# A change to a kernel

A Trainium2 kernel in Tile for eight cores. Each change is traced through the code before it is run; then its result is given, and at the end why.

## The inputs

From the reference program:

~~~python
kernel_name = 'mk_recurrent_d1_jaxref_r8_7c90e2'
~~~

The reference program's inputs, by name, type and shape, before any split over the cores:

~~~text
L0_attn_x: bfloat16 [4, 1024, 256]
L0_attn_q_w: bfloat16 [256, 256]
L0_attn_q_b: bfloat16 [256]
L0_attn_k_w: bfloat16 [256, 256]
L0_attn_k_b: bfloat16 [256]
L0_attn_v_w: bfloat16 [256, 256]
L0_attn_v_b: bfloat16 [256]
L0_attn_o_w: bfloat16 [256, 256]
L0_attn_o_b: bfloat16 [256]
L0_ffn_gate_w: bfloat16 [256, 8]
L0_ffn_fc1_w: bfloat16 [8, 256, 256]
L0_ffn_fc1_b: bfloat16 [8, 256]
L0_ffn_fc2_w: bfloat16 [8, 256, 256]
L0_ffn_fc2_b: bfloat16 [8, 256]
L0_ffn_alpha: bfloat16 [8]
~~~

## The kernel

This version passes the check below.

~~~python
from contextlib import ExitStack
import concourse.bass as bass
from concourse import mybir
F32 = mybir.dt.float32
BF16 = mybir.dt.bfloat16
U32 = mybir.dt.uint32
ACTF = mybir.ActivationFunctionType
ALU = mybir.AluOpType
ENG = mybir.EngineType
SHIFT = 38.0
EPS = 1e-5
def input_shard_spec():
    return {"L0_attn_x": (("core_a", "core_b"), None, None)}
def kernel(tc, ins, outs):
    nc = tc.nc
    out = outs[0]
    x = ins["L0_attn_x"]
    with ExitStack() as st:
        st.enter_context(nc.allow_low_precision(reason="bf16 operands, fp32 accumulation"))
        st.enter_context(nc.allow_non_contiguous_dma(reason="small bias loads"))
        sb = st.enter_context(tc.sbuf_pool(name="sb", bufs=1))
        wk = st.enter_context(tc.sbuf_pool(name="wk", bufs=2))
        lnp = st.enter_context(tc.sbuf_pool(name="lnp", bufs=4))
        pb = st.enter_context(tc.sbuf_pool(name="pb", bufs=5))
        big = st.enter_context(tc.psum_pool(name="big", bufs=3))
        sm = st.enter_context(tc.psum_pool(name="sm", bufs=1))
        dram = st.enter_context(tc.tile_pool(name="dr", bufs=1, space=bass.MemoryType.DRAM))
        st.enter_context(tc.manual_schedule(
            engines={ENG.PE, ENG.Activation, ENG.DVE, ENG.Pool, ENG.SP}))
        xr = x[0].rearrange("(j p) d -> p j d", p=128)
        xa = sb.tile([128, 8, 256], BF16, name="xa")
        wnat = {n: sb.tile([128, 2, 256], BF16, name=f"w{n}n") for n in "qkvo"}
        qraw = sb.tile([1, 4, 4, 16], BF16, name="qraw")
        kraw = sb.tile([1, 4, 4, 16], BF16, name="kraw")
        vcol = sb.tile([128, 2], BF16, name="vcol")
        obraw = sb.tile([1, 256], BF16, name="obraw")
        qA = sb.tile([128, 4, 4, 32], BF16, name="qA")
        kA = sb.tile([128, 4, 4, 32], BF16, name="kA")
        qR = sb.tile([128, 128], BF16, name="qR")
        kR = sb.tile([128, 128], BF16, name="kR")
        gwt = sb.tile([128, 2, 8], BF16, name="gwt")
        f1 = sb.tile([128, 8, 2, 256], BF16, name="f1")
        f2 = sb.tile([128, 8, 2, 256], BF16, name="f2")
        fb1 = sb.tile([128, 8, 2], BF16, name="fb1")
        alp = sb.tile([128, 8], BF16, name="alp")
        def load_x(eng, t):
            js = slice(2 * t, 2 * t + 2)
            eng.dma_start(out=xa[:, js, :], in_=xr[:, js, :])
        def load_w(eng, n):
            eng.dma_start(
                out=wnat[n][:],
                in_=ins[f"L0_attn_{n}_w"][:, :].rearrange("(c p) d -> p c d", p=128),
            )
        def load_f(eng, t_, n, e):
            eng.dma_start(
                out=t_[:, e : e + 4],
                in_=ins[f"L0_ffn_{n}_w"][e : e + 4].rearrange("e (c p) i -> p e c i", p=128),
            )
        epst = sb.tile([128, 1], F32, name="epst")
        nc.vector.memset(epst[:], EPS)
        dum = sb.tile([128, 1], F32, name="dum")
        nc.scalar.activation(out=dum[:], in_=epst[:], func=ACTF.Sqrt, bias=epst[:])
        load_x(nc.sync, 0)
        load_w(nc.sync, "q")
        load_x(nc.sync, 1)
        load_w(nc.sync, "k")
        nc.sync.dma_start(
            out=qraw[:], in_=ins["L0_attn_q_b"][:].rearrange("(o t g d) -> o t g d", o=1, t=4, g=4)
        )
        nc.sync.dma_start(
            out=kraw[:], in_=ins["L0_attn_k_b"][:].rearrange("(o t g d) -> o t g d", o=1, t=4, g=4)
        )
        load_x(nc.sync, 2)
        load_x(nc.sync, 3)
        load_w(nc.sync, "v")
        nc.sync.dma_start(
            out=gwt[:], in_=ins["L0_ffn_gate_w"][:, :].rearrange("(c p) e -> p c e", p=128)
        )
        def iota(ap, pat, base=0, cm=0):
            nc.gpsimd.iota(ap, pat, base=base, channel_multiplier=cm,
                           allow_small_or_imprecise_dtypes=True)
        pidx = sb.tile([128, 1], F32, name="pidx")
        idc = sb.tile([128, 128], F32, name="idc")
        jlo = sb.tile([128, 128], F32, name="jlo")
        irow = sb.tile([33, 128], F32, name="irow")
        thr = sb.tile([128, 1], F32, name="thr")
        par = sb.tile([128, 8], F32, name="par")
        mhalf = sb.tile([128, 4], F32, name="mhalf")
        hsrc = sb.tile([128, 2], F32, name="hsrc")
        wqT = sb.tile([128, 2, 16, 32], BF16, name="wqT")
        wkT = sb.tile([128, 2, 16, 32], BF16, name="wkT")
        VA = sb.tile([128, 8, 16, 32], BF16, name="VA")
        ones = sb.tile([128, 128], BF16, name="ones")
        cmb = sb.tile([128, 4, 32], BF16, name="cmb")
        cT = sb.tile([128, 4, 128], BF16, name="cT")
        fb2 = sb.tile([128, 256], BF16, name="fb2")
        obr = sb.tile([128, 256], BF16, name="obr")
        ident = sb.tile([128, 128], BF16, name="ident")
        hv = sb.tile([128, 1], F32, name="hv")
        perm = sb.tile([128, 128], BF16, name="perm")
        mA = sb.tile([128, 2, 128], BF16, name="mA")
        mB = sb.tile([128, 2, 64], BF16, name="mB")
        iota(pidx[:], [[0, 1]], cm=1)
        iota(idc[:], [[1, 128]])
        iota(jlo[:, 0:64], [[2, 64]])
        iota(jlo[:, 64:128], [[2, 64]], base=1)
        nc.gpsimd.memset(wqT[:], 0.0)
        nc.vector.memset(hsrc[:, 0:1], 0.0)
        nc.vector.memset(hsrc[:, 1:2], 1.0)
        nc.vector.memset(mhalf[:], -0.5)
        warmt = sb.tile([128, 512], BF16, name="warmt")
        nc.vector.memset(warmt[:], 0.0)
        nc.vector.memset(qA[:], 0.0)
        nc.vector.memset(kA[:], 0.0)
        nc.vector.memset(qR[:], 0.0)
        nc.vector.memset(kR[:], 0.0)
        nc.vector.memset(qR[0:1, :], 1.0)
        nc.vector.memset(kR[0:1, :], 1.0)
        nc.vector.memset(qA[0:1, :, :, 0:1], 1.0)
        nc.vector.memset(qA[0:1, :, :, 18:19], 1.0)
        nc.vector.memset(qA[32:33, :, :, 17:18], 1.0)
        nc.vector.memset(kA[0:1, :, :, 17:18], 1.0)
        nc.vector.memset(kA[0:1, :, :, 18:19], -SHIFT)
        nc.vector.memset(kA[32:33, :, :, 0:1], -1.0)
        nc.vector.tensor_scalar(out=ident[:], in0=idc[:], scalar1=pidx[:], scalar2=None,
                                op0=ALU.is_equal)
        iota(irow[:], [[2, 128]])
        nc.gpsimd.memset(wkT[:], 0.0)
        nc.gpsimd.memset(VA[:, :, :, 0:1], 1.0)
        nc.gpsimd.memset(VA[:, :, :, 17:32], 0.0)
        for g in range(4):
            iota(thr[32 * g : 32 * g + 32, :], [[0, 1]], cm=4)
        iota(par[:], [[1, 8]])
        nc.gpsimd.memset(ones[:], 1.0)
        nc.gpsimd.memset(cmb[:], 0.0)
        nc.gpsimd.memset(cT[:], 0.0)
        nc.gpsimd.memset(fb2[:], 0.0)
        nc.gpsimd.memset(obr[:], 0.0)
        every = sb.tile([128, 4, 8, 256], BF16, name="every")
        cc = st.enter_context(
            tc.collective(replica_groups=[list(range(8))], shared_outs=[every[:]], sems=3)
        )
        pid = nc.partition_id()
        h = pid % 2
        xo = sb.tile([128, 4, 256], BF16, name="xo")
        xor = x[0].rearrange("(t p h) d -> h p t d", t=4, p=128, h=2)
        nc.sync.dma_start(out=xo[:], in_=xor[bass.ds(h, 1)][0])
        load_f(nc.sync, f1, "fc1", 0)
        nc.sync.dma_start(out=vcol[:], in_=ins["L0_attn_v_b"][:].rearrange("(c p) -> p c", p=128))
        nc.sync.dma_start(out=obraw[:], in_=ins["L0_attn_o_b"][:].partition_broadcast(1))
        nc.sync.dma_start(
            out=fb1[:], in_=ins["L0_ffn_fc1_b"][:, :].rearrange("e (c p) -> p e c", p=128)
        )
        load_f(nc.sync, f1, "fc1", 4)
        nc.sync.dma_start(out=alp[:], in_=ins["L0_ffn_alpha"][:].partition_broadcast(128))
        load_w(nc.sync, "o")
        nc.sync.dma_start(out=fb2[0:8, :], in_=ins["L0_ffn_fc2_b"][:, :])
        load_f(nc.sync, f2, "fc2", 0)
        load_f(nc.sync, f2, "fc2", 4)
        def c_perm():
            nc.vector.tensor_copy(out=hv[:], in_=hsrc[:, bass.ds(h, 1)])
            nc.vector.tensor_scalar(out=jlo[:, 0:64], in0=jlo[:, 0:64], scalar1=hv[:],
                                    scalar2=None, op0=ALU.add)
            nc.vector.tensor_scalar(out=jlo[:, 64:128], in0=jlo[:, 64:128], scalar1=hv[:],
                                    scalar2=None, op0=ALU.subtract)
            nc.vector.tensor_scalar(out=perm[:], in0=jlo[:], scalar1=pidx[:], scalar2=None,
                                    op0=ALU.is_equal)
        def c_rows():
            nc.vector.tensor_copy(out=qR[32:33, :], in_=jlo[32:33, :])
            nc.vector.tensor_scalar(out=kR[32:33, :], in0=irow[32:33, :], scalar1=hv[32:33, :],
                                    scalar2=None, op0=ALU.add)
            nc.vector.tensor_copy(out=qA[0:1, :, :, 1:17], in_=qraw[:])
            nc.vector.tensor_scalar(out=kA[0:1, :, :, 1:17], in0=kraw[:], scalar1=0.25,
                                    scalar2=None, op0=ALU.mult)
        def mask_consts():
            for b in range(2):
                thb = sb.tile([128, 1], F32, name=f"thb{b}")
                nc.vector.tensor_scalar(out=thb[:], in0=thr[:], scalar1=2.0 * b, scalar2=hv[:],
                                        op0=ALU.add, op1=ALU.add)
                nc.vector.tensor_scalar(out=mB[:, b, :], in0=jlo[:, 0:64], scalar1=thb[:],
                                        scalar2=None, op0=ALU.is_equal)
                nc.vector.tensor_scalar(out=mA[:, b, :], in0=jlo[:], scalar1=thb[:],
                                        scalar2=-1.0e30, op0=ALU.is_gt, op1=ALU.mult)
        CQ = sb.tile([128, 4, 128], F32, name="CQ")
        CK = sb.tile([128, 4, 128], F32, name="CK")
        def cq_ck():
            for A, r, C, tag in ((qA, qR, CQ, "mm"), (kA, kR, CK, "oacc")):
                cp = sm.tile([128, 4, 128], F32, name=tag, tag=tag)
                for T in range(4):
                    nc.tensor.matmul(out=cp[:, T, :], lhsT=A[:, T].rearrange("o g d -> o (g d)"),
                                     rhs=r[:], start=True, stop=True)
                nc.scalar.activation(out=C[:], in_=cp[:], func=ACTF.Copy)
        wvT = sb.tile([128, 2, 256], BF16, name="wvT")
        woT = sb.tile([128, 2, 256], BF16, name="woT")
        def wtrans(n):
            tag = "mm" if n in "qo" else "oacc"
            ps = sm.tile([128, 2, 256], BF16, name=tag, tag=tag)
            for oc in range(2):
                for kc in range(2):
                    nc.tensor.transpose(
                        out=ps[:, kc, oc * 128 : (oc + 1) * 128],
                        in_=wnat[n][:, oc, kc * 128 : (kc + 1) * 128],
                        identity=ident[:],
                    )
            return ps
        def wev(n, ps):
            if n in "qk":
                nc.scalar.activation(
                    out=(wqT if n == "q" else wkT)[:, :, :, 1:17],
                    in_=ps[:].rearrange("p c (h d) -> p c h d", d=16),
                    func=ACTF.Copy, scale=1.0 if n == "q" else 0.25,
                )
            else:
                nc.scalar.activation(out=(wvT if n == "v" else woT)[:], in_=ps[:], func=ACTF.Copy)
        def fold_bias():
            bp = sm.tile([1, 256], F32, name="mm", tag="mm")
            for kc in range(2):
                nc.tensor.matmul(out=bp[:], lhsT=vcol[:, kc : kc + 1], rhs=woT[:, kc, :],
                                 start=kc == 0, stop=kc == 1)
            nc.vector.tensor_tensor(out=obr[0:1, :], in0=bp[:], in1=obraw[:], op=ALU.add)
        xn = sb.tile([128, 8, 256], BF16, name="xn")
        xnT = sb.tile([128, 2, 8, 128], BF16, name="xnT")
        QT = sb.tile([128, 4, 8, 128], BF16, name="QT")
        KT = sb.tile([128, 4, 4, 128], BF16, name="KT")
        lnb = {}
        def ln_stats(t):
            st6 = lnp.tile([128, 2, 6], F32, name="st6")
            mv = lnp.tile([128, 2, 2], F32, name="mv")
            rs = lnp.tile([128, 2], F32, name="rs")
            for i in range(2):
                nc.vector.bn_stats(out=st6[:, i, :], in_=xa[:, 2 * t + i, :])
            for i in range(2):
                nc.vector.bn_aggr(out=mv[:, i, :], in_=st6[:, i, :])
            nc.scalar.activation(out=rs[:], in_=mv[:, :, 1], func=ACTF.Sqrt, bias=epst[:])
            lnb[t] = (mv, rs)
        def ln_apply(t):
            mv, rs = lnb[t]
            nc.vector.reciprocal(out=rs[:], in_=rs[:])
            for i in range(2):
                nc.vector.tensor_scalar(
                    out=xn[:, 2 * t + i, :], in0=xa[:, 2 * t + i, :], scalar1=mv[:, i, 0:1],
                    scalar2=rs[:, i : i + 1], op0=ALU.subtract, op1=ALU.mult,
                )
        def trans(t):
            ps = big.tile([128, 2, 2, 128], F32, name="big", tag="big")
            for kc in range(2):
                for i in range(2):
                    nc.tensor.matmul(
                        out=ps[:, kc, i, :], lhsT=xn[:, 2 * t + i, kc * 128 : (kc + 1) * 128],
                        rhs=perm[:], start=True, stop=True,
                    )
            nc.scalar.activation(out=xnT[:, :, 2 * t : 2 * t + 2, :], in_=ps[:], func=ACTF.Copy)
        qps = {}
        kvs = {}
        def q_mm(t):
            qp = qps[t] = big.tile([128, 4, 256], F32, name="big", tag="big")
            for T in range(4):
                for kc in range(2):
                    nc.tensor.matmul(
                        out=qp[:, T, :], lhsT=wqT[:, kc, 4 * T : 4 * T + 4, :],
                        rhs=xnT[:, kc, 2 * t : 2 * t + 2, :], start=kc == 0, stop=kc == 1,
                    )
        def q_ev(t):
            nc.vector.tensor_tensor(
                out=QT[:, :, 2 * t : 2 * t + 2, :],
                in0=qps[t][:].rearrange("p t (j c) -> p t j c", j=2),
                in1=CQ[:].unsqueeze(2).to_broadcast([128, 4, 2, 128]), op=ALU.add)
        def kv_mm(t):
            kv = kvs[t] = big.tile([128, 2, 512], F32, name="big", tag="big")
            kp = kv[:, 0].rearrange("p (t c) -> p t c", t=4)
            for T in range(4):
                for kc in range(2):
                    nc.tensor.matmul(
                        out=kp[:, T, :], lhsT=wkT[:, kc, 4 * T : 4 * T + 4, :],
                        rhs=xnT[:, kc, 2 * t : 2 * t + 2, 0:64], start=kc == 0, stop=kc == 1,
                    )
            vp = kv[:, 1].rearrange("p (j c) -> p j c", j=2)
            for i in range(2):
                for kc in range(2):
                    nc.tensor.matmul(
                        out=vp[:, i, :], lhsT=xnT[:, kc, 2 * t + i, :], rhs=wvT[:, kc, :],
                        start=kc == 0, stop=kc == 1,
                    )
        def k_ev(t):
            nc.vector.tensor_tensor(
                out=KT[:, :, t, :], in0=kvs[t][:, 0].rearrange("p (t c) -> p t c", t=4),
                in1=CK[:], op=ALU.add)
        def v_ev(t):
            nc.scalar.activation(
                out=VA[:, 2 * t : 2 * t + 2, :, 1:17],
                in_=kvs[t][:, 1].rearrange("p (j h d) -> p j h d", j=2, d=16), func=ACTF.Copy)
        def warm(n):
            wp = big.tile([128, 2, 512], F32, name="big", tag="big")
            for i in range(n):
                nc.tensor.matmul(out=wp[:, 0, :], lhsT=warmt[:, 0:128], rhs=warmt[:],
                                 start=True, stop=True)
        xoT = sb.tile([128, 2, 512], BF16, name="xoT")
        G = sb.tile([128, 8, 512], BF16, name="G")
        fb1f = sb.tile([128, 8, 2], F32, name="fb1f")
        def router_pe():
            ps = big.tile([128, 2, 512], F32, name="big", tag="big")
            for kc in range(2):
                for J in range(8):
                    nc.tensor.matmul(
                        out=ps[:, kc, 64 * J : 64 * J + 64],
                        lhsT=xa[:, J, kc * 128 : (kc + 1) * 128], rhs=perm[:, 0:64],
                        start=True, stop=True)
            nc.scalar.activation(out=xoT[:], in_=ps[:], func=ACTF.Copy)
        def router_lg():
            lgp = sm.tile([128, 5, 8], F32, name="mm", tag="mm")
            for t in range(4):
                for kc in range(2):
                    nc.tensor.matmul(out=lgp[:, t, :], lhsT=xoT[:, kc, 128 * t : 128 * t + 128],
                                     rhs=gwt[:, kc, :], start=kc == 0, stop=kc == 1)
            for kc in range(2):
                nc.tensor.matmul(out=lgp[:, 4, :], lhsT=ones[:], rhs=gwt[:, kc, :],
                                 start=kc == 0, stop=kc == 1)
            return lgp
        def fb1c():
            nc.vector.tensor_copy(out=fb1f[:], in_=fb1[:])
        def router_stats():
            st2 = sb.tile([128, 4, 6], F32, name="st2")
            mv2 = sb.tile([128, 4, 2], F32, name="mv2")
            rs2 = sb.tile([128, 4], F32, name="rs2")
            for t in range(4):
                nc.vector.bn_stats(out=st2[:, t, :], in_=xo[:, t, :])
            for t in range(4):
                nc.vector.bn_aggr(out=mv2[:, t, :], in_=st2[:, t, :])
            nc.vector.tensor_scalar(out=rs2[:], in0=mv2[:, :, 1], scalar1=EPS, scalar2=None,
                                    op0=ALU.add)
            nc.gpsimd.tensor_tensor(out=rs2[:], in0=rs2[:], in1=mhalf[:], op=ALU.pow)
            return mv2, rs2
        def router_dve(lgp, rst):
            mv2, rs2 = rst
            gs = sb.tile([128, 8], F32, name="gs")
            nc.vector.tensor_copy(out=gs[:], in_=lgp[:, 4, :])
            lg = sb.tile([128, 4, 8], F32, name="lg")
            nmg = sb.tile([128, 4, 8], F32, name="nmg")
            bc = [128, 4, 8]
            nc.gpsimd.tensor_tensor(out=nmg[:], in0=gs[:].unsqueeze(1).to_broadcast(bc),
                                    in1=mv2[:, :, 0:1].to_broadcast(bc), op=ALU.mult)
            nc.vector.tensor_tensor(out=lg[:], in0=lgp[:, 0:4, :], in1=nmg[:], op=ALU.subtract)
            return lg, rs2, bc
        def router_dve1(r):
            lg, rs2, bc = r
            nc.vector.tensor_tensor(out=lg[:], in0=lg[:],
                                    in1=rs2[:].unsqueeze(2).to_broadcast(bc), op=ALU.mult)
            mx = sb.tile([128, 4, 8], F32, name="mx")
            mi = sb.tile([128, 4, 8], U32, name="mi")
            for t in range(4):
                nc.vector.max(out=mx[:, t, :], in_=lg[:, t, :])
            for t in range(4):
                nc.vector.max_index(out=mi[:, t, :], in_max=mx[:, t, :], in_values=lg[:, t, :])
            mif = sb.tile([128, 4, 2], F32, name="mif")
            nc.vector.tensor_copy(out=mif[:], in_=mi[:, :, 0:2])
            dl = sb.tile([128, 4], F32, name="dl")
            ex = sb.tile([128, 4], F32, name="ex")
            w12 = sb.tile([128, 4, 2], F32, name="w12")
            nc.gpsimd.tensor_tensor(out=dl[:], in0=mx[:, :, 1], in1=mx[:, :, 0], op=ALU.subtract)
            oh = sb.tile([128, 4, 2, 8], F32, name="oh")
            bc4 = [128, 4, 2, 8]
            nc.vector.tensor_tensor(
                out=oh[:], in0=par[:].unsqueeze(1).unsqueeze(1).to_broadcast(bc4),
                in1=mif[:].unsqueeze(3).to_broadcast(bc4), op=ALU.is_equal)
            return lg, oh, dl, ex, w12, bc, bc4
        def router_exp(r):
            nc.scalar.activation(out=r[3][:], in_=r[2][:], func=ACTF.Tanh, scale=0.5)
        def router_dve2(r):
            lg, oh, dl, ex, w12, bc, bc4 = r
            for k in range(2):
                nc.gpsimd.tensor_scalar(out=w12[:, :, k], in0=ex[:], scalar1=k - 0.5, scalar2=0.5,
                                        op0=ALU.mult, op1=ALU.add)
            nc.gpsimd.tensor_tensor(out=oh[:], in0=oh[:],
                                    in1=w12[:].unsqueeze(3).to_broadcast(bc4), op=ALU.mult)
            nc.gpsimd.tensor_tensor(out=lg[:], in0=oh[:, :, 0, :], in1=oh[:, :, 1, :], op=ALU.add)
            nc.gpsimd.tensor_tensor(out=cmb[:, :, 0:8], in0=lg[:],
                                    in1=alp[:].unsqueeze(1).to_broadcast(bc), op=ALU.mult)
        def router_out():
            cps = sm.tile([32, 4, 128], BF16, name="mm", tag="mm")
            for t in range(4):
                nc.tensor.transpose(out=cps[:, t, :], in_=cmb[:, t, :], identity=ident[:])
            nc.vector.tensor_copy(out=cT[0:32], in_=cps[:])
            cd = dram.tile([8, 512], BF16, name="cd")
            nc.sync.dma_start(out=cd[:], in_=cT[0:8].rearrange("p t c -> p (t c)"))
            for e in range(0, 8, 4):
                nc.sync.dma_start(out=G[:, e : e + 4], in_=cd[e : e + 4, :].partition_broadcast(128))
        hT = sb.tile([128, 8, 2, 512], BF16, name="hT")
        def ffn1(e):
            hp = big.tile([128, 2, 512], F32, name="big", tag="big")
            for ic in range(2):
                for kc in range(2):
                    nc.tensor.matmul(
                        out=hp[:, ic, :], lhsT=f1[:, e, kc, ic * 128 : (ic + 1) * 128],
                        rhs=xnT[:, kc, :, 0:64], start=kc == 0, stop=kc == 1,
                    )
            for ic in range(2):
                nc.scalar.activation(out=hT[:, e, ic, :], in_=hp[:, ic, :], func=ACTF.Gelu,
                                     bias=fb1f[:, e, ic : ic + 1])
        def hmul(e):
            nc.vector.tensor_tensor(
                out=hT[:, e], in0=hT[:, e], in1=G[:, e].unsqueeze(1).to_broadcast([128, 2, 512]),
                op=ALU.mult)
        gt = sb.tile([128, 4, 256], F32, name="gt")
        def ffn2(a):
            box = {}
            def first(i):
                if i == 0:
                    box["fp"] = sm.tile([128, 2, 256], F32, name="mm", tag="mm")
                nc.tensor.matmul(out=box["fp"][:, i, :], lhsT=cT[:, 2 * a + i, :], rhs=fb2[:],
                                 start=i == 0, stop=False, skip_group_check=True)
            def mid(i, e, ic):
                c = 128 * (2 * a + i)
                nc.tensor.matmul(
                    out=box["fp"][:, i, :], lhsT=hT[:, e, ic, c : c + 128], rhs=f2[:, e, ic, :],
                    start=False, stop=e == 7 and ic == 1, skip_group_check=True)
            def last():
                th = wk.tile([128, 2, 256], F32, name="th")
                nc.scalar.activation(out=th[:], in_=box["fp"][:], func=ACTF.Tanh, scale=0.5)
                nc.vector.scalar_tensor_tensor(out=gt[:, 2 * a : 2 * a + 2, :], in0=th[:],
                                               scalar=1.0, in1=box["fp"][:], op0=ALU.add,
                                               op1=ALU.mult)
            l = [lambda i=i: first(i) for i in range(2)]
            for e in range(8):
                for ic in range(2):
                    for i in range(2):
                        l.append(lambda i=i, e=e, ic=ic: mid(i, e, ic))
            l.append(last)
            return l
        oaccs = {}
        Ps = {}
        aTs = {}
        def qk_exp(t, J):
            imm = float(128 * J - 256 * t)
            odd = J == 2 * t + 1
            w = 64 if odd else 128
            lo = 128 - w
            P = pb.tile([128, 4, 4, 128], BF16, name="P")
            Ps[t, J] = P
            for gp in range(2):
                s = big.tile([128, 2, 512], F32, name="big", tag="big")
                for T in range(4):
                    for g2 in range(2):
                        g = 2 * gp + g2
                        nc.tensor.matmul(
                            out=s[:, g2, T * w : T * w + w],
                            lhsT=QT[32 * g : 32 * g + 32, T, J, :],
                            rhs=KT[32 * g : 32 * g + 32, T, t, lo:128],
                            start=T == 0, stop=T == 3 and J < 2 * t,
                            tile_position=(32 * g, 0), skip_group_check=True,
                        )
                if J >= 2 * t:
                    for b in range(2):
                        for g2 in range(2):
                            g = 2 * gp + g2
                            nc.tensor.matmul(
                                out=s[:, g2, 0 : 4 * w].rearrange(
                                    "p (t c) -> p t c", t=4)[:, :, 0:64],
                                lhsT=mA[32 * g : 32 * g + 32, b, :],
                                rhs=mB[32 * g : 32 * g + 32, b, :].unsqueeze(1).to_broadcast(
                                    [32, 4, 64]),
                                start=False, stop=b == 1,
                                tile_position=(32 * g, 0), skip_group_check=True,
                            )
                nc.scalar.activation(
                    out=P[:, 2 * gp : 2 * gp + 2, :, lo:128],
                    in_=s[:, :, 0 : 4 * w].rearrange("p g (t c) -> p g t c", t=4),
                    func=ACTF.Exp, bias=imm)
        def pv(t, J):
            if J == 0:
                oaccs[t] = sm.tile([128, 4, 128], F32, name="oacc", tag="oacc")
            P = Ps.pop((t, J))
            lo = 64 if J == 2 * t + 1 else 0
            for T in range(4):
                for g in range(4):
                    nc.tensor.matmul(
                        out=oaccs[t][32 * g : 32 * g + 32, T, lo:128],
                        lhsT=VA[:, J, 4 * T + g, :], rhs=P[:, g, T, lo:128],
                        start=J == 0 and T == 0, stop=J == 2 * t + 1,
                        tile_position=(0, 32 * g), skip_group_check=True)
        def ev_o(t):
            os_ = wk.tile([128, 4, 128], BF16, name="os")
            nc.vector.tensor_copy(out=os_[:], in_=oaccs[t][:])
            return os_
        def norm(os_):
            tp = sm.tile([128, 4, 4, 32], BF16, name="oacc", tag="oacc")
            for T in range(4):
                nc.tensor.transpose(out=tp[:, T].rearrange("p g d -> p (g d)"), in_=os_[:, T, :],
                                    identity=ident[:])
            rc = wk.tile([128, 4, 4, 1], F32, name="rc")
            nc.vector.reciprocal(out=rc[:], in_=tp[:, :, :, 0:1])
            at = wk.tile([128, 16, 16], BF16, name="at")
            nc.vector.tensor_tensor(out=at[:].rearrange("p (t g) d -> p t g d", t=4),
                                    in0=tp[:, :, :, 1:17],
                                    in1=rc[:].to_broadcast([128, 4, 4, 16]), op=ALU.mult)
            return at
        def trans_o(t, at):
            aps = sm.tile([128, 2, 128], BF16, name="oacc", tag="oacc")
            atf = at[:].rearrange("p h d -> p (h d)")
            for kc in range(2):
                nc.tensor.transpose(out=aps[:, kc, :], in_=atf[:, kc * 128 : (kc + 1) * 128],
                                    identity=ident[:])
            aTs[t] = sb.tile([128, 2, 128], BF16, name=f"aT{t}")
            nc.vector.tensor_copy(out=aTs[t][:], in_=aps[:])
        def final(t, n, k):
            sp = sm.tile([128, n, 256], F32, name="mm", tag="mm")
            for i in range(n):
                nc.tensor.matmul(out=sp[:, i, :], lhsT=ones[:], rhs=obr[:], start=i == 0,
                                 stop=False, skip_group_check=True)
                for kc in range(2):
                    nc.tensor.matmul(out=sp[:, i, :], lhsT=aTs[t + i][:, kc, :], rhs=woT[:, kc, :],
                                     start=False, stop=kc == 1, skip_group_check=True)
            ts = slice(t, t + n)
            v = wk.tile([128, n, 256], F32, name="v")
            nc.vector.scalar_tensor_tensor(out=v[:], in0=gt[:, ts, :], scalar=0.5, in1=sp[:],
                                           op0=ALU.mult, op1=ALU.mult)
            ot = sb.tile([128, n, 256], BF16, name=f"ot{t}")
            nc.vector.tensor_tensor(out=ot[:], in0=v[:], in1=xo[:, ts, :], op=ALU.add)
            ev = every[:, ts] if n == 1 else every[:, ts].rearrange("p t r d -> p r t d")
            src = ot[:, 0, :] if n == 1 else ot[:]
            inc = 0
            for i in range(n):
                inc += cc.remote_dma_broadcast_einops(
                    every[:, t + i], ot[:, i, :], remote_sem=cc.sems[k],
                    repeat="R p f -> S p R f")
            cc.wait_inc(cc.sems[k], inc, acquire=[every[:, ts]])
            orr = out[:, :, :].rearrange("b (t p h) d -> t p b (h d)", t=4, p=128, h=2)
            for i in range(n):
                nc.sync.dma_start(
                    out=orr[t + i], in_=every[:, t + i].rearrange("p (b h) d -> p b (h d)", h=2))
        warm(5)
        c_perm()
        pq = wtrans("q")
        wev("q", pq)
        ln_stats(0)
        pk = wtrans("k")
        ln_stats(1)
        ln_apply(0)
        c_rows()
        warm(3)
        trans(0)
        wev("k", pk)
        ln_stats(2)
        ln_apply(1)
        warm(4)
        cq_ck()
        q_mm(0)
        trans(1)
        pv_ = wtrans("v")
        ln_apply(2)
        ln_stats(3)
        wev("v", pv_)
        q_ev(0)
        kv_mm(0)
        q_mm(1)
        k_ev(0)
        ln_apply(3)
        trans(2)
        v_ev(0)
        q_ev(1)
        kv_mm(1)
        k_ev(1)
        trans(3)
        v_ev(1)
        q_mm(2)
        router_pe()
        q_ev(2)
        fb1c()
        ffn1(0)
        kv_mm(2)
        v_ev(2)
        k_ev(2)
        ffn1(1)
        q_mm(3)
        q_ev(3)
        ffn1(2)
        kv_mm(3)
        v_ev(3)
        k_ev(3)
        mask_consts()
        rst = router_stats()
        ffn1(3)
        po = wtrans("o")
        wev("o", po)
        ffn1(4)
        lgp = router_lg()
        rr = router_dve(lgp, rst)
        rr = router_dve1(rr)
        ffn1(5)
        ffn1(6)
        router_exp(rr)
        router_dve2(rr)
        fold_bias()
        ffn1(7)
        units = [(t, J) for t in range(4) for J in range(2 * t + 2)]
        fa, fb = ffn2(0), ffn2(1)
        def fill(l, n):
            for _ in range(min(n, len(l))):
                l.pop(0)()
        pend = []
        stage = {}
        for k, (t, J) in enumerate(units):
            qk_exp(t, J)
            pend.append((t, J))
            if k == 1:
                router_out()
            if k == 5:
                for e in range(8):
                    hmul(e)
            fill(fa if 6 <= k < 11 else fb if 13 <= k < 18 else [], 7)
            if stage:
                tt = stage["t"]
                if stage["n"] == 1:
                    stage["at"] = norm(stage["os"])
                    stage["n"] = 2
                    continue
                trans_o(tt, stage["at"])
                stage = {}
            for _ in range(2):
                if len(pend) > 1:
                    u = pend.pop(0)
                    pv(*u)
                    if u[1] == 2 * u[0] + 1:
                        stage = {"t": u[0], "n": 1, "os": ev_o(u[0])}
                        break
            if k == 12:
                final(0, 2, 0)
            if k == 19:
                final(2, 1, 1)
        pv(*pend.pop(0))
        os_ = ev_o(3)
        at = norm(os_)
        trans_o(3, at)
        final(3, 1, 2)
~~~

## The check

Each version is built for the chip and then run in the instruction-level simulator with its race detector on. The run must end, and the outputs must be finite and agree with the reference within bounds. A version can fail by a data race, a semaphore race, a deadlock, NaN or inf, wrong values, a read of memory that it has not written, or a refusal by the build. The simulator fills memory that was never written with NaN and refuses most reads of bytes that still belong to an earlier tile. Tile gives a tile its slot at its first write; tiles of one tag take their slots in the order in which the code first writes them, while other ready work may be reordered; a deadlock over slots is found when the kernel is built.

## Change 1, to the kernel above

~~~diff
--- before.py
+++ after.py
@@ -7,7 +7,10 @@
 ACTF = mybir.ActivationFunctionType
 ALU = mybir.AluOpType
 ENG = mybir.EngineType
-SHIFT = 38.0
+AX = mybir.AxisListType
+SHIFT = 25.0
+HI = 75.0
+LO = 68.0
 EPS = 1e-5
 def input_shard_spec():
     return {"L0_attn_x": (("core_a", "core_b"), None, None)}
@@ -181,6 +184,127 @@
                                         scalar2=None, op0=ALU.is_equal)
                 nc.vector.tensor_scalar(out=mA[:, b, :], in0=jlo[:], scalar1=thb[:],
                                         scalar2=-1.0e30, op0=ALU.is_gt, op1=ALU.mult)
+        sel = sb.tile([128, 2, 4, 16], BF16, name="sel")
+        inv = sb.tile([16, 4, 4, 2], F32, name="inv")
+        lov = sb.tile([16, 4], F32, name="lov")
+        mN = sb.tile([128, 2, 128], BF16, name="mN")
+        mpad = sb.tile([128, 4, 4, 32], BF16, name="mpad")
+        gm = sb.tile([16, 4, 4], F32, name="gm")
+        gsqs = {}
+        def guard_memsets():
+            nc.gpsimd.memset(sel[:], 0.0)
+            for g in range(4):
+                for T in range(4):
+                    c = 4 * T + g
+                    nc.gpsimd.memset(sel[32 * g : 32 * g + 32, 0, T, c : c + 1], 1.0)
+            nc.gpsimd.memset(inv[:], 0.0)
+            for t in range(1, 4):
+                for J in range(2 * t + 2):
+                    if (t, J) != (1, 1):
+                        lim = HI + SHIFT + max(0, 256 * t - 128 * J - 127)
+                        nc.gpsimd.memset(inv[:, t, J // 2, J % 2 : J % 2 + 1], 1.0 / (lim * lim))
+            nc.gpsimd.memset(lov[:, 0:1], 0.0)
+            nc.gpsimd.memset(lov[:, 1:4], 1.0 / (LO - SHIFT))
+            nc.gpsimd.memset(mpad[:], 0.0)
+        def guard_consts():
+            d1 = sb.tile([128, 2], F32, name="gd1")
+            tok = sb.tile([128, 2], F32, name="tok")
+            nc.vector.tensor_scalar(out=d1[:, 0:1], in0=thr[:], scalar1=4.0, scalar2=None,
+                                    op0=ALU.is_ge)
+            nc.vector.tensor_scalar(out=d1[:, 1:2], in0=thr[:], scalar1=64.0, scalar2=d1[:, 0:1],
+                                    op0=ALU.is_le, op1=ALU.mult)
+            nc.vector.tensor_scalar(out=sel[:, 0], in0=sel[:, 0], scalar1=d1[:, 1:2], scalar2=None,
+                                    op0=ALU.mult)
+            nc.vector.tensor_scalar(out=sel[:, 1], in0=sel[:, 0], scalar1=-1.0, scalar2=None,
+                                    op0=ALU.mult)
+            nc.vector.tensor_scalar(out=tok[:, 0:1], in0=pidx[:], scalar1=2.0, scalar2=hv[:],
+                                    op0=ALU.mult, op1=ALU.add)
+            nc.vector.tensor_scalar(out=tok[:, 1:2], in0=tok[:, 0:1], scalar1=-128.0, scalar2=None,
+                                    op0=ALU.add)
+            for b in range(2):
+                nc.vector.tensor_scalar(out=mN[:, b, :], in0=jlo[:], scalar1=tok[:, b : b + 1],
+                                        scalar2=-1.0e30, op0=ALU.is_gt, op1=ALU.mult)
+        def guard_sq(t):
+            gsq = gsqs[t] = wk.tile([128, 4, 512], BF16, name="gsq")
+            js = slice(2 * t, 2 * t + 2)
+            q = QT[:, :, js, :].rearrange("p t j c -> p t (j c)")
+            nc.gpsimd.tensor_tensor(out=gsq[:, :, 0:256], in0=q, in1=q, op=ALU.mult)
+            nc.gpsimd.tensor_tensor(out=gsq[:, :, 256:384], in0=KT[t][:], in1=KT[t][:],
+                                    op=ALU.mult)
+            for j in range(2):
+                nc.gpsimd.tensor_tensor(
+                    out=gsq[:, :, 384 + 64 * j : 448 + 64 * j], in0=QT[:, :, 2 * t + j, 0:64],
+                    in1=KT[t][:, :, 64 * j : 64 * j + 64], op=ALU.mult)
+        def guard_pe(t):
+            gp = sm.tile([16, 4, 128], F32, name="mm", tag="mm")
+            for T in range(4):
+                for s_, a, b in ((0, 0, 3), (1, 3, 4)):
+                    nc.tensor.matmul(
+                        out=gp[:, a:b, :], lhsT=sel[:, s_, T, :],
+                        rhs=gsqs[t][:, T, 128 * a : 128 * b], start=T == 0 and s_ == 0,
+                        stop=T == 3, skip_group_check=True)
+            nc.vector.tensor_reduce(out=gm[:, t, :], in_=gp[:], axis=AX.X, op=ALU.max)
+        def flag_out(name, terms):
+            fp = sm.tile([1, 1], F32, name="mm", tag="mm")
+            for i, (v, n) in enumerate(terms):
+                nc.tensor.matmul(out=fp[:], lhsT=v[:], rhs=ones[0:n, 0:1], start=i == 0,
+                                 stop=i == len(terms) - 1)
+            f = sb.tile([1, 1], U32, name=name)
+            nc.vector.tensor_scalar(out=f[:], in0=fp[:], scalar1=1.0, scalar2=None, op0=ALU.min)
+            return f
+        def guard_flag():
+            cs = sb.tile([16, 36], F32, name="cs")
+            c4 = cs[:, 0:32].rearrange("p (t c j) -> p t c j", t=4, c=4)
+            bc = [16, 4, 4, 2]
+            nc.vector.tensor_tensor(
+                out=c4, in0=gm[:, :, 2:3].unsqueeze(3).to_broadcast(bc),
+                in1=gm[:, :, 0:2].unsqueeze(1).to_broadcast(bc), op=ALU.mult)
+            nc.vector.tensor_tensor(out=c4, in0=c4, in1=inv[:], op=ALU.mult)
+            nc.vector.tensor_tensor(out=cs[:, 32:36], in0=gm[:, :, 3], in1=lov[:], op=ALU.mult)
+            cm = sb.tile([16, 1], F32, name="cm")
+            nc.vector.tensor_reduce(out=cm[:], in_=cs[:], axis=AX.X, op=ALU.max)
+            v16 = sb.tile([16, 1], BF16, name="v16")
+            nc.vector.tensor_scalar(out=v16[:], in0=cm[:], scalar1=1.0, scalar2=None,
+                                    op0=ALU.is_gt)
+            return flag_out("flgA", [(v16, 16)])
+        def max_piece(t, J, g, mx):
+            s_ = sm.tile([128, 4, 128], F32, name="mm", tag="mm")
+            for T in range(4):
+                nc.tensor.matmul(
+                    out=s_[:, T, :], lhsT=KT[t][32 * g : 32 * g + 32, T, :],
+                    rhs=QT[32 * g : 32 * g + 32, T, J, :], start=T == 0,
+                    stop=T == 3 and J < 2 * t, tile_position=(32 * g, 0), skip_group_check=True)
+            if J >= 2 * t:
+                nc.tensor.matmul(
+                    out=s_[:], lhsT=ident[:],
+                    rhs=mN[:, J - 2 * t, :].unsqueeze(1).to_broadcast([128, 4, 128]),
+                    start=False, stop=True, skip_group_check=True)
+            nc.vector.tensor_reduce(out=mx[:, J, g, :], in_=s_[:], axis=AX.X, op=ALU.max)
+        def max_apply(t, mx):
+            m = mx[:, 0]
+            if t:
+                nc.vector.tensor_scalar(out=m, in0=m, scalar1=-256.0 * t, scalar2=None, op0=ALU.add)
+            for J in range(1, 2 * t + 2):
+                nc.vector.scalar_tensor_tensor(out=m, in0=mx[:, J], scalar=128.0 * J - 256.0 * t,
+                                               in1=m, op0=ALU.add, op1=ALU.max)
+            nc.vector.tensor_scalar(out=mpad[:, :, :, 18].rearrange("p t g -> p g t"), in0=m,
+                                    scalar1=-1.0, scalar2=None, op0=ALU.mult)
+            kp = sm.tile([128, 4, 128], F32, name="mm", tag="mm")
+            for T in range(4):
+                nc.tensor.matmul(out=kp[:, T, :], lhsT=mpad[:, T].rearrange("p g d -> p (g d)"),
+                                 rhs=ident[:], start=True, stop=True)
+            nc.vector.tensor_tensor(out=KT[t][:], in0=KT[t][:], in1=kp[:], op=ALU.add)
+        def true_max(t, tag):
+            mx = sb.tile([128, 2 * t + 2, 4, 4], F32, name=f"mx{tag}{t}")
+            for J in range(2 * t + 2):
+                for g in range(4):
+                    max_piece(t, J, g, mx)
+            max_apply(t, mx)
+        def if_flag(f, tiles, tag):
+            rv = nc.values_load(f[0:1, 0:1], engines=[ENG.PE, ENG.DVE], min_val=0, max_val=1)
+            with tc.If(rv == 1):
+                for t in tiles:
+                    true_max(t, tag)
         CQ = sb.tile([128, 4, 128], F32, name="CQ")
         CK = sb.tile([128, 4, 128], F32, name="CK")
         def cq_ck():
@@ -221,7 +345,7 @@
         xn = sb.tile([128, 8, 256], BF16, name="xn")
         xnT = sb.tile([128, 2, 8, 128], BF16, name="xnT")
         QT = sb.tile([128, 4, 8, 128], BF16, name="QT")
-        KT = sb.tile([128, 4, 4, 128], BF16, name="KT")
+        KT = [sb.tile([128, 4, 128], BF16, name=f"KT{t}") for t in range(4)]
         lnb = {}
         def ln_stats(t):
             st6 = lnp.tile([128, 2, 6], F32, name="st6")
@@ -283,7 +407,7 @@
                     )
         def k_ev(t):
             nc.vector.tensor_tensor(
-                out=KT[:, :, t, :], in0=kvs[t][:, 0].rearrange("p (t c) -> p t c", t=4),
+                out=KT[t][:], in0=kvs[t][:, 0].rearrange("p (t c) -> p t c", t=4),
                 in1=CK[:], op=ALU.add)
         def v_ev(t):
             nc.scalar.activation(
@@ -444,7 +568,7 @@
                         nc.tensor.matmul(
                             out=s[:, g2, T * w : T * w + w],
                             lhsT=QT[32 * g : 32 * g + 32, T, J, :],
-                            rhs=KT[32 * g : 32 * g + 32, T, t, lo:128],
+                            rhs=KT[t][32 * g : 32 * g + 32, T, lo:128],
                             start=T == 0, stop=T == 3 and J < 2 * t,
                             tile_position=(32 * g, 0), skip_group_check=True,
                         )
@@ -527,6 +651,7 @@
             for i in range(n):
                 nc.sync.dma_start(
                     out=orr[t + i], in_=every[:, t + i].rearrange("p (b h) d -> p b (h d)", h=2))
+        guard_memsets()
         warm(5)
         c_perm()
         pq = wtrans("q")
@@ -556,9 +681,11 @@
         ln_apply(3)
         trans(2)
         v_ev(0)
+        guard_sq(0)
         q_ev(1)
         kv_mm(1)
         k_ev(1)
+        guard_sq(1)
         trans(3)
         v_ev(1)
         q_mm(2)
@@ -569,15 +696,20 @@
         kv_mm(2)
         v_ev(2)
         k_ev(2)
+        guard_consts()
+        guard_sq(2)
         ffn1(1)
         q_mm(3)
         q_ev(3)
+        guard_pe(0)
         ffn1(2)
         kv_mm(3)
         v_ev(3)
         k_ev(3)
         mask_consts()
         rst = router_stats()
+        guard_sq(3)
+        guard_pe(1)
         ffn1(3)
         po = wtrans("o")
         wev("o", po)
@@ -586,48 +718,79 @@
         rr = router_dve(lgp, rst)
         rr = router_dve1(rr)
         ffn1(5)
+        guard_pe(2)
         ffn1(6)
         router_exp(rr)
         router_dve2(rr)
         fold_bias()
+        guard_pe(3)
         ffn1(7)
-        units = [(t, J) for t in range(4) for J in range(2 * t + 2)]
-        fa, fb = ffn2(0), ffn2(1)
+        fA = guard_flag()
+        if_flag(fA, (1, 2, 3), "a")
+        units = [(t, J) for t in (2, 3, 1, 0) for J in range(2 * t + 2)]
+        fa, fb = ffn2(1), ffn2(0)
+        mx0 = sb.tile([128, 2, 4, 4], F32, name="mx0")
+        mx11 = sb.tile([128, 2, 4, 4], F32, name="mx11")
+        pieces = [(1, 1, g, mx11) for g in range(4)] + [
+            (0, J, g, mx0) for J in range(2) for g in range(4)]
         def fill(l, n):
             for _ in range(min(n, len(l))):
                 l.pop(0)()
+        def piece(n):
+            for _ in range(min(n, len(pieces))):
+                max_piece(*pieces.pop(0))
         pend = []
         stage = {}
         for k, (t, J) in enumerate(units):
+            if k == 14:
+                if_flag(fB, (1,), "b")
             qk_exp(t, J)
             pend.append((t, J))
             if k == 1:
                 router_out()
-            if k == 5:
+            if 1 <= k < 6:
+                piece(1)
+            if k == 6:
+                max_apply(0, mx0)
+                m11 = sb.tile([128, 1], F32, name="m11")
+                nc.vector.tensor_reduce(out=m11[:], in_=mx11[:, 1], axis=AX.XY, op=ALU.max)
+                v128 = sb.tile([128, 1], BF16, name="v128")
+                nc.vector.tensor_scalar(out=v128[:], in0=m11[:], scalar1=HI + 128.0, scalar2=None,
+                                        op0=ALU.is_gt)
+                fB = flag_out("flgB", [(v128, 128)])
+            if k == 6:
                 for e in range(8):
                     hmul(e)
-            fill(fa if 6 <= k < 11 else fb if 13 <= k < 18 else [], 7)
+            fill(fa if 7 <= k < 12 else fb if 12 <= k < 17 else [], 7)
+            done = False
             if stage:
                 tt = stage["t"]
                 if stage["n"] == 1:
                     stage["at"] = norm(stage["os"])
                     stage["n"] = 2
-                    continue
-                trans_o(tt, stage["at"])
-                stage = {}
-            for _ in range(2):
-                if len(pend) > 1:
-                    u = pend.pop(0)
-                    pv(*u)
-                    if u[1] == 2 * u[0] + 1:
-                        stage = {"t": u[0], "n": 1, "os": ev_o(u[0])}
-                        break
-            if k == 12:
-                final(0, 2, 0)
-            if k == 19:
-                final(2, 1, 1)
-        pv(*pend.pop(0))
-        os_ = ev_o(3)
+                    done = True
+                else:
+                    trans_o(tt, stage["at"])
+                    stage = {}
+            if not done:
+                for i in range(2):
+                    if len(pend) > 1:
+                        u = pend.pop(0)
+                        pv(*u)
+                        if i == 0 and 1 <= k < 6:
+                            piece(1)
+                        if u[1] == 2 * u[0] + 1:
+                            stage = {"t": u[0], "n": 1, "os": ev_o(u[0])}
+                            break
+            if 1 <= k < 6:
+                piece(1)
+            if k == 17:
+                final(2, 2, 0)
+        trans_o(1, stage["at"])
+        while pend:
+            pv(*pend.pop(0))
+        os_ = ev_o(0)
+        final(1, 1, 1)
         at = norm(os_)
-        trans_o(3, at)
-        final(3, 1, 2)
+        trans_o(0, at)
+        final(0, 1, 2)
~~~

### Trace

1. Hunks, in order.
 - Constants: `AX`, `SHIFT = 25.0`, `HI`, `LO`.
 - Helpers: the guard functions, `max_piece`, `max_apply`, `true_max`, `if_flag`. Their PSUM tiles all come from `sm` under tag "mm"; `gsq` comes from `wk`; small tiles come from `sb`.
 - `KT` becomes a list of four tiles [128, 4, 128]; `k_ev` and `qk_exp` index it by t.
 - Calls: `guard_memsets` first, then `guard_sq`, `guard_consts` and `guard_pe` spread through the projections.
 - Main loop: `if_flag(fA, (1, 2, 3), "a")` before it; units in the order t = 2, 3, 1, 0; `fa` = `ffn2(1)`, `fb` = `ffn2(0)`; fill windows 7 to 11 and 12 to 16; pieces at k 1 to 5; `max_apply` and `fB` at k = 6; `if_flag(fB, (1,), "b")` at k = 14.
 - Tail: `final(2, 2, 0)` at k = 17, then `final(1, 1, 1)` and `final(0, 1, 2)`.

2. `KT` split. The old slice `KT[:, :, t, :]` becomes `KT[t][:]`, the same shape [128, 4, 128], written by `k_ev(t)`. The reader `KT[t][32 * g : 32 * g + 32, T, lo:128]` drops one index. All four `k_ev` calls precede the loop, so the bytes are written before use.

3. PSUM space. `big` is 2 banks times 3, which is 6; "mm" and "oacc" take one each, 8 in all. The new "mm" tiles are `gp` [16, 4, 128] F32 (2 KiB), `s_` 2 KiB, `kp` 2 KiB and `fp` [1, 1]. Each fits one bank. Tag "mm" has exactly one slot, because `sm` has `bufs=1`; every new user must therefore find it released.

4. `gsq` slots: two. Written by `guard_sq(0)`, (1), (2), (3); read last by `guard_pe(0)` to (3). `guard_sq(2)` is written in the code before `guard_pe(0)`, so Pool waits there. Does PE's path to `guard_pe(0)` need something that Pool does later? It needs `sel` (Pool at the start, DVE in `guard_consts`), `gsq` 0 (Pool, earlier), and matmul inputs from ACT and DVE. Nothing later on Pool. `guard_sq(3)` likewise waits for `guard_pe(1)`, which needs `gsq` 1. The `pow` of `router_stats` stands before `guard_sq(3)` on Pool, so it is not trapped behind it. No cycle comes from these two.

5. Reads of unwritten bytes. `gm` is [16, 4, 4]; `guard_pe(t)` fills row t with 4 columns, since 512 / 128 = 4, for all four t before `guard_flag`. `cs` columns 0 to 31 come from `c4`, 32 to 35 from the `lov` product. `inv` and `lov` are memset. `mx11` is written only at J = 1, and only `mx11[:, 1]` is read. `mpad` is memset and column 18 is overwritten. `tok` column 0 precedes column 1. All of these have writers.

6. `max_piece` accumulation. T = 0 has `start`, which by the Trainium skill's PSUM page clears the bits of the whole 2 KiB bank over the quadrants written; T = 1 to 3 then overwrite their own columns. The masked matmul with `ident` adds over all columns, whose bits are set by then. Sound. The operand partitions 32g match `tile_position`. `gp` works the same way: only T = 0, s_ = 0 starts; columns 384 to 511 find clear bits at T = 0.

7. Operands. The Pool instructions added touch SBUF only. The DVE ones take at most one PSUM input: `kp` with `KT[t]`, `gp` alone, `s_` alone, `fp` alone. `flag_out` multiplies BF16 `v` with BF16 `ones` on matching partitions 0 to n-1. SBUF grows by about 8 KiB for `gsq` plus small tiles, small against the partition.

8. Main loop order. k 0–5 is t = 2, k 6–13 is t = 3, k 14–17 is t = 1, k 18–19 is t = 0. Pieces: at k = 1, `pend` holds 2, so one piece goes before, one after the first `pv`, one at the end: three. By k = 4 all 12 are done. `max_apply(0, mx0)` at k = 6 comes after all of them and before `qk_exp(0, ...)` at k = 18.

9. Stages. At k = 6 `pv(2, 5)` runs, norm at 7, `trans_o(2)` at 8. At k = 14 `pv(3, 7)`, norm at 15, `trans_o(3)` at 16. So `final(2, 2, 0)` at k = 17 has both `aTs`. At k = 18 `pv(1, 3)`, norm at 19, and `trans_o(1, stage["at"])` follows the loop. That leaves (0, 0) and (0, 1) in `pend`, drained by the while loop. The `gt` halves match: `ffn2(1)` gives 2:4 for the first final.

10. Fill windows against tag "mm". `ffn2` lists hold 2 + 32 + 1 = 35 entries, 7 per k, so five k each. `fa` opens `box["fp"]` at k = 7 and its `last` runs at k = 11. The k = 6 users (`kp`, the flag's `fp`) come before it. `fb` opens its `fp` at k = 12 and `last` is entry 35, at k = 16. Does another "mm" tile get its first write between k = 12 and k = 16?

11. Yes. At the top of k = 14, `if_flag(fB, (1,), "b")` runs `true_max(1, "b")`, whose `max_piece` does `s_ = sm.tile([128, 4, 128], F32, name="mm", tag="mm")` and whose matmuls write it. At that point `fb` has run 14 entries: 2 `first` and 12 `mid`. The remaining 20 `mid` matmuls, then `last` with its Tanh and `scalar_tensor_tensor`, still access `fp`. They are issued at k = 14 to 16, after the If in the code.

12. Can this unwind? `s_` needs the only "mm" slot, held by `fp`. `fp` is released after its last readers in `last`, which need the 20 later `mid` matmuls on PE. Those stand behind the If on PE's stream, under `manual_schedule`, and an If is a discrete unit that others cannot be moved into. The wait is circular. Whether the flag is 0 at run time does not matter, since slots are allocated for the traced body.

13. The first If, `if_flag(fA, ...)`, finds "mm" free: `flag_out`'s `fp` was read by its `tensor_scalar`, and no `ffn2` tile is open. `final` at k = 17 also comes after k = 16. So only the If at k = 14 collides.

14. Weighing. The slot cycle at k = 14 exists on every schedule and is met while the kernel is built, before any value is computed. A builder refusal over `values_load` or a tile made inside an If is possible, but no printed line shows one. Forecast: a deadlock over the single "mm" slot, between `fb`'s open `fp` and the `s_` of `true_max(1, "b")`.

Verdict before the run: it deadlocks (chance of passing: 4 in 100).

### Result

The version deadlocked.

~~~text
concourse.bass_interp.DeadlockException: Deadlock detected!
Tile mm_1984 (needed by I-1982, BassTileConditionalBlock from kernel.py::305) is waiting for a slot of tag 'mm' (without tag= or offset=, a tile's tag is its name) of pool 'sm' (bufs=1); all of that tag's slots are held by mm_1895.
If the tiles on a line above must be live at the same time, raise bufs= for their tag or give some of them another tag.
Core 0, ins I-2101, InstMatmult from kernel.py::568 deadlocked waiting for instruction I-2098, InstTensorTensor from kernel.py::296 to complete in instruction I-2101
Core 0, ins I-2101, InstMatmult from kernel.py::568 deadlocked waiting for instruction I-1982, BassTileConditionalBlock from kernel.py::305 to start in instruction I-2101
Core 0, ins I-2102, InstMatmult from kernel.py::568 deadlocked waiting for instruction I-2098, InstTensorTensor from kernel.py::296 to complete in instruction I-2102
Core 0, ins I-2102, InstMatmult from kernel.py::568 deadlocked waiting for instruction I-2101, InstMatmult from kernel.py::568 to start in instruction I-2102
Core 0, ins I-2103, InstMatmult from kernel.py::568 deadlocked waiting for instruction I-2102, InstMatmult from kernel.py::568 to start in instruction I-2103
Core 0, ins I-2104, InstMatmult from kernel.py::568 deadlocked waiting for instruct
~~~

## Trying a fix

Steps 10 to 12 found it: `mm_1895` is the `fp` of `fb`, `mm_1984` the If's first `s_` (I-1982), and the `qk_exp` matmul I-2101 waits behind. At k = 12 `fa` has closed and `fb` is unopened, so the If fits there.

~~~diff
--- before.py
+++ after.py
@@ -743,5 +743,5 @@
         stage = {}
         for k, (t, J) in enumerate(units):
-            if k == 14:
+            if k == 12:
                 if_flag(fB, (1,), "b")
             qk_exp(t, J)
~~~

`fa` runs its 35th entry at k = 11, and `fb` opens only after the If at the top of k = 12. `fB` exists since k = 6, and `KT[1]` is first read by the main loop at k = 14. `final(2, 2, 0)` still follows `fb`, which ends at k = 16. The remaining risk is a fault hidden by the deadlock: a race around the conditional writes of `KT[t]`, or wrong values from the guards. Neither shows in the code, so passing is likely. Chance of passing: 82 in 100.

The patched version passed the check.

The pass confirms that moving the If to k = 12 cures the slot deadlock; the patched version was not run on a chip. Nothing of the change is given up, but `qk_exp(3, 6)` and `qk_exp(3, 7)` now stand after the If. The forecast's "`KT[1]` is first read by the main loop at k = 14" is false: `max_piece(1, 1, g, mx11)` reads it at k = 1 and 2; only its first `qk_exp` is at k = 14.

## Why change 1 failed

A tile holds its slot until its last access, and an If starts as one unit, so it cannot take a slot whose release stands behind it in an engine's fixed order. This is the allocator's and the builder's rule; the flag's value plays no part.

Before the change, the window 6 to 10 for `fa` and 13 to 17 for `fb` had no other "mm" user inside: `router_out` came at k = 1, and the two `final` calls in the loop at k = 12 and k = 19.

On a chip. The build stops while the instructions are being ordered, so no program exists and nothing reaches a chip.

The trace in hindsight. The forecast was right, and steps 10 to 12 decided it; recounted, they hold. Step 12 rested partly on the ordering of PE's stream, and the message confirms it with matmuls waiting for the conditional block "to start". The blocked `mid` matmuls are not visible in the cut message. Step 14's doubt over `values_load` and tiles inside an If is settled: the patched version keeps both and passes. Step 13's clearance of the first If also stands, since that If is unchanged there.

To carry over. When a conditional block that allocates a tile is placed in an interleaved loop, list every tile of the same tag whose accesses straddle that point; with `bufs=1`, one such tile is a deadlock when its release needs an access that the fixed order keeps behind the block, even if the branch is never taken.
